# A change to a kernel

A Trainium2 kernel in raw Bass. Each change is traced through the code before it is run; then its result is given, and at the end why.

## The inputs

From the reference program:

~~~python
kernel_name = 'mk_audio_tower_d1_tok_audfeat1024_r4_648c46'
~~~

The reference program's inputs, by name, type and shape:

~~~text
x: float32 [8, 375, 128]
L0_tok_W: float32 [256, 640]
L0_tok_b: float32 [256]
L0_tok_gamma: float32 [256]
L0_tok_beta: float32 [256]
L0_tok_running_mean: float32 [256]
L0_tok_running_var: float32 [256]
L0_attn_attn_W: float32 [256, 768]
L0_attn_attn_b: float32 [768]
L0_attn_out_W: float32 [256, 256]
L0_attn_out_b: float32 [256]
L0_ffn_gate_w: float32 [16, 256]
L0_ffn_w1: float32 [16, 128, 256]
L0_ffn_w3: float32 [16, 128, 256]
L0_ffn_w2: float32 [16, 256, 128]
L0_ffn_sw1: float32 [128, 256]
L0_ffn_sw3: float32 [128, 256]
L0_ffn_sw2: float32 [256, 128]
~~~

## The kernel

This version passes the check below. Parts that the changes do not touch are left out, as marked.

~~~python
from contextlib import ExitStack
import numpy as np
import concourse.bass as bass
from concourse import mybir
B, T_IN, FEAT = 8, 375, 128
CONTEXT = 5
T = T_IN - (CONTEXT - 1)
D = 256
KC = D // 128
NT = -(-T // 128)
TP = NT * 128
ROWS = [min(128, T - 128 * t) for t in range(NT)]
H, HS = 16, 16
HH = H // 2
GROUPS = H // 4
# ... lines 16 to 25 stand in the diff
REGION = B * T + 128
MAX_TILES = (B * T * TOPK + E * 127) // 128
TILES_OF_ONE = -(-B * T // 128)
DEEP = 8
SHARED = NT * B
BESIDE = NT * (B - 2)
EARLY = 48
assert EARLY % DEEP == 0 and 128 * EARLY <= (B - 2) * T * TOPK - E * 127
LATE = MAX_TILES - EARLY
SLOTS = SHARED + EARLY + LATE
# ... lines 36 to 48 stand in the diff
I32 = mybir.dt.int32
ALU = mybir.AluOpType
# ... lines 51 to 60 stand in the diff
def stages(s):
    return {"F": s + 2 < B, "M": 0 <= s + 1 < B, "E": 0 <= s < B, "R": 0 <= s - 1 < B, "T": s == B - 1}
# ... lines 63 to 70 stand in the diff
                plan[s, name, k] = (i, was and (was[0], was[1], was[2] - s))
                held[i] = (name, k, s + AHEAD[stage])
# ... lines 73 to 79 left out
def build(nc, xT_d, convw_d, vec_d, cols_d, qkb_d, wqkv_d, wo_d, gate_d, w13_d, w2_d, out_d):
    with ExitStack() as ctx:
        def sb(name, shape, dt=F32):
            return ctx.enter_context(nc.sbuf_tensor(name, shape, dt))
        def ps(name):
# ... lines 85 to 91 stand in the diff
        conv_b, gamma, beta, mean, var, out_b = [vec[:, i, :] for i in range(6)]
# ... lines 93 to 97 left out
        qkb = sb("qkb", [128, 2, KC])
# ... lines 99 to 108 left out
        V = [sb(f"V{p}", [128, NT, H, VW]) for p in range(2)]
# ... lines 110 to 112 left out
        nmT = sb("nmT", [PARTS * HH, TP], BF16)
# ... lines 114 to 120 left out
        n2s = [sb(f"n2_{p}", [128, NT, ROW]) for p in range(2)]
        tri_bf = sb("tri_bf", [128, 128], BF16)
        ones_bf = sb("ones_bf", [128, 128], BF16)
        padding = sb("padding", [128, ROW])
# ... lines 125 to 165 left out
        w2 = sb("w2", [128, NE, D])
        early = ExitStack()
        def sbe(name, shape, dt=F32):
# ... lines 169 to 181 stand in the diff
            Qs.append(sbe(f"Qs{p}", [XROWS, H, TP], BF16))
            Ks.append(sbe(f"Ks{p}", [XROWS, H, TP], BF16))
        P = sbe("P", [128, 8, 2, T])
        early.close()
        w13 = sb("w13", [128, KC, NE, 2 * HID])
# ... lines 187 to 193 left out
        yc = sb("yc", [128, GATHERED, TOPK, D])
# ... lines 195 to 200 stand in the diff
        route_const, route_init = sem("route_const"), sem("route_init")
        conv_ready, conv_chain, bn_ready, h_ready = sem("conv_ready"), sem("conv_chain"), sem("bn_ready"), sem("h_ready")
        ln_chain, rstd_ready, n1_ready = sem("ln_chain"), sem("rstd_ready"), sem("n1_ready")
        n1t_ready, qk_ready, p1_ready = sem("n1t_ready"), sem("qk_ready"), sem("p1_ready")
        p2_done, parts_ready = sem("p2_done"), sem("parts_ready")
        qk_stored = [sem(f"qk_stored{i}") for i in range(2)]
        stack_in = [sem(f"stack_in{i}") for i in range(2)]
        v_mm_ready = sem("v_mm_ready")
        mxa_ready, mxb_ready, mxa_done, mxb_done = sem("mxa_ready"), sem("mxb_ready"), sem("mxa_done"), sem("mxb_done")
        nm_chain, nmt_ready, = sem("nm_chain"), sem("nmt_ready")
        nmax_in = [sem(f"nmax_in{i}") for i in range(2)]
        ex_ready, exp_done, masked = sem("ex_ready"), sem("exp_done"), sem("masked")
        pv_ready, raw_ready, rawt_ready, rden_ready = sem("pv_ready"), sem("raw_ready"), sem("rawt_ready"), sem("rden_ready")
        ott_ready, out_ready = sem("ott_ready"), sem("out_ready")
        ln2_chain, rstd2_ready, n2_ready, shared_sent = sem("ln2_chain"), sem("rstd2_ready"), sem("n2_ready"), sem("shared_sent")
        resid_ready, waited = sem("resid_ready"), sem("waited")
        w_in = sem("w_in")
        n2t_ready, logits_ready, ranks_ready = sem("n2t_ready"), sem("logits_ready"), sem("ranks_ready")
        rt_chain, chosen_ready, margin_ready, e4_ready = sem("rt_chain"), sem("chosen_ready"), sem("margin_ready"), sem("e4_ready")
        position_ready, rows_sent, late_sent, pad_const, pad_sent, tail_sent = sem("position_ready"), sem("rows_sent"), sem("late_sent"), sem("pad_const"), sem("pad_sent"), sem("tail_sent")
        tb_chain, counted, table_ready = sem("tb_chain"), sem("counted"), sem("table_ready")
# ... lines 222 to 231 left out
        evac = {name: sem(f"{name}_evacuated") for name in PER_BATCH}
        def wait(eng, s, value):
            if not isinstance(value, int) or value > 0:
                eng.wait_ge(s, value)
        def wait_apart(eng, s, value):
            wait(eng, s, value)
            if not isinstance(value, int):
                eng.sem_inc(waited, 1)
# ... lines 240 to 253 left out
        def before(j):
            return 1 if j < TIGHT else 2
        def table_place(k, late):
# ... lines 257 to 275 stand in the diff
                    sp.wait_ge(v_mm_ready, NT * B)
                    sp.wait_ge(parts_ready, 4 * B)
                    sp.wait_ge(resid_ready, NT * B)
                    for half in range(2):
# ... lines 280 to 304 stand in the diff
                    store_rows(s - 1)
            def store_rows(b):
                sp.wait_ge(n2_ready, NT * (b + 1))
                for t in range(NT):
                    row = 128 * (NT * b + t)
                    sp.dma_start(expert_rows[row:row + 128, 0:D], n2s[b % 2][:, t, 0:D]).then_inc(shared_sent, 16)
            sp.wait_ge(pad_const, 5)
            sp.dma_start(expert_rows[NE * REGION:NE * REGION + 128], padding[:]).then_inc(pad_sent, 16)
            sp.dma_start(results[TOPK * B * T:], padding[0:TOPK * (128 - ROWS[-1]), 0:D]).then_inc(tail_sent, 16)
            steps(sp, step)
            slot_regs = [sp.alloc_register(f"row{u}") for u in range(DEEP)]
            region_regs = [sp.alloc_register(f"region{e}") for e in range(E)]
            sp.wait_ge(pad_sent, 16)
            sp.wait_ge(shared_sent, 16 * BESIDE)
            sp.wait_ge(ex_ready, H * (B - 1))
            sp.wait_ge(masked, H * (B - 1))
            def load_slot(j):
                kind, n = ORDER[j]
                u = j % DEEP
                if j >= DEEP:
                    sp.wait_ge(rowt_ready, j - DEEP + 1)
                    wait(sp, place_ready, experts_before(j - DEEP + 1))
                if kind == "shared":
                    sp.dma_start(rows[:, u, 0:D], expert_rows[128 * n:128 * (n + 1), 0:D]).then_inc(rows_in[u], 16)
                    return
                if n % DEEP == 0:
                    many = min(DEEP, EARLY + LATE - n)
                    sp.load(slot_regs[0:many], slot_row_i[0:1, n:n + many])
                row = sp.snap(slot_regs[n % DEEP], min_val=0, max_val=NE * REGION)
                sp.dma_start(rows[:, u, :], expert_rows[bass.ds(row, 128)]).then_inc(rows_in[u], 16)
            def pad_region(e):
                row = sp.snap(region_regs[e], min_val=0, max_val=NE * REGION)
                sp.dma_start(expert_rows[bass.ds(row, 128)], padding[:]).then_inc(pad_sent, 16)
            first_pad = LAST_ROUTE + 2 * DEEP + 4
            for j in range(SLOTS):
                if j == DEEP:
                    store_rows(B - 2)
                if ORDER[j] == ("expert", 0):
                    sp.wait_ge(table_ready, 2)
# ... lines 344 to 349 left out
                if first_pad <= j < first_pad + E // 2:
                    pad_region(2 * (j - first_pad))
                    pad_region(2 * (j - first_pad) + 1)
                if ORDER[j] == ("shared", BESIDE):
                    sp.wait_ge(shared_sent, 16 * SHARED)
                if ORDER[j] == ("expert", EARLY):
                    sp.wait_ge(table_ready, 4)
                    sp.wait_ge(pad_sent, 16 * (E + 1))
                    sp.wait_ge(late_sent, 16 * NT * TOPK * 2)
                load_slot(j)
# ... lines 360 to 375 left out
        def _(pe):
# ... lines 377 to 422 left out
            def step(s, p, F, M, X, R):
                f, m = s + 2, s + 1
                def bank(name, k):
                    b, was = plan(s, name, k)
# ... lines 427 to 442 stand in the diff
                    pe.matmul(mx[:, 1, 128:384], q[0:SROWS, h, 128:256], k[0:SROWS, h, 0:256], start=False, stop=True,
                              skip_group_check=True).then_inc(mxb_ready, 1)
# ... lines 445 to 488 left out
                def project_qk(u):
                    w = bank("qk", u)
                    half, qk = u // 2, u % 2
# ... lines 492 to 501 stand in the diff
                    w = bank("v", t)
                    for c in range(KC):
# ... lines 504 to 510 stand in the diff
                        mm = pe.transpose(w.bitcast(BF16)[0:PARTS * HH, 128 * t:128 * (t + 1)],
                                          nm_parts[:, t, :, :].rearrange("p a h -> p (a h)"), ident_bf[:])
                    mm.then_inc(nmt_ready, 1)
# ... lines 514 to 528 left out
                def fold_bias():
                    pe.wait_ge(const_in, 16 * N_WEIGHTS)
                    pe.wait_ge(dve_const, 2)
                    for c in range(KC):
                        mm = pe.matmul(pv[:, 0, 0:D], vb_col[:, c:c + 1].to_broadcast([128, 128]), wo[:, c, :],
                                       start=(c == 0), stop=(c == KC - 1))
# ... lines 535 to 550 stand in the diff
                        transpose_n2(s, p, h - 2)
                    if X and h == 5:
                        transpose_raw(0)
                    if R and h == 5:
# ... lines 555 to 562 stand in the diff
                        project_qk(h - 10)
                    if R and h == 12:
# ... lines 565 to 567 left out
                    if X and h == 13:
# ... lines 569 to 607 stand in the diff
# ... lines 608 to 672 left out
            def slot(j):
                if j + 1 < SLOTS:
                    transpose_rows(j + 1)
                hidden_units(j)
                if j >= 1:
                    transpose_hidden(j - 1)
# ... lines 679 to 685 stand in the diff
# ... lines 686 to 696 left out
        def _(act):
# ... lines 698 to 703 left out
            def step(s, p, F, M, X, R):
                f, m = s + 2, s + 1
                def bank(name, k):
                    return work[:, plan(s, name, k)[0], :]
# ... lines 708 to 720 left out
                def first_part(u):
                    half, qk = u // 2, u % 2
                    if not M and u == 0:
# ... lines 724 to 735 stand in the diff
                        act.wait_ge(pv_ready, GROUPS * (s + 1))
                    if not X and t == 0:
                        act.wait_ge(v_const, 2)
# ... lines 739 to 745 stand in the diff
                                         ACT.Copy).then_inc(evac["mt"], 1)
# ... lines 747 to 749 left out
                if F:
                    wait_apart(act, conv_ready, NT * f)
# ... lines 752 to 762 stand in the diff
                        exponentials(h)
                    if R and 2 <= h < 2 + KC:
                        copy_n2T(s, h - 2)
                    if R and h == 9:
# ... lines 767 to 774 stand in the diff
                        second_part(h - 11)
                    if X and h in (4, 8, 12):
# ... lines 777 to 812 stand in the diff
                wait(act, hid_ready, j - 1)
                nc.scalar.activation(rowsT[:, j % 2, :], rowT_place(j), ACT.Copy).then_inc(rowT_copied, 1)
            def slot(j):
                if j + 1 < SLOTS:
                    copy_rowsT(j + 1)
                act.wait_ge(hid_ready, j + 1)
                wait(act, hidden_ready, j - 1)
                nc.scalar.activation(silu[:, j % 2, :], hid_place(j)[:, 0:HID], ACT.Silu).then_inc(silu_ready, 1)
# ... lines 821 to 828 left out
            for n in range(B * NT):
# ... lines 830 to 833 left out
                if even < ROWS[t]:
                    act.dma_start(out_d[row + even:row + ROWS[t]],
                                  total[even:ROWS[t], n % SUMMED, :]).then_inc(out_sent[n % SUMMED], 16)
        @block.vector
# ... lines 838 to 848 stand in the diff
            dve.wait_ge(dve_const, 2)
            nc.vector.tensor_tensor(bn_shift[:], mean, bn_scale[:], ALU.mult).then_inc(dve_const, 1)
            dve.wait_ge(dve_const, 3)
# ... lines 852 to 862 stand in the diff
            def route_logits(s, p):
                nc.vector.tensor_scalar(n2s[1 - p][:, :, C_PLACE:C_PLACE + TOPK], n2s[1 - p][:, :, C_PLACE:C_PLACE + TOPK], float(2 * TOPK * T), None,
                                        ALU.add).then_inc(rt_chain, 1)
                dve.wait_ge(logits_ready, s)
                nc.vector.tensor_copy(logit[:].rearrange("p t e -> p (t e)"), route_place(s, "lg", 0)[:, 0:NT * E]).then_inc(evac["lg"], 1)
# ... lines 868 to 901 left out
            def route_positions(s, p):
# ... lines 903 to 914 left out
                nc.vector.tensor_reduce(row_f[:], picked[:], AX.X, ALU.add).then_inc(rt_chain, 1)
                after(s, 13)
                wait(dve, rows_sent, 16 * NT * TOPK * min(s - 1, B - 2))
                if s == B:
                    dve.wait_ge(late_sent, 16 * NT * TOPK)
                wait(dve, shared_sent, 16 * NT * (s - 1))
                nc.vector.tensor_copy(row_i[:], row_f[:]).then_inc(position_ready, 1)
            def step(s, p, F, M, X, R):
# ... lines 923 to 929 stand in the diff
                    nc.vector.tensor_reduce(nmax[:, 0, h:h + 1], mx[:, 1, 0:128], AX.X, ALU.max, negate=True)
                    nc.vector.tensor_reduce(nmax[:, 1, h:h + 1], mx[:, 1, 128:384], AX.X, ALU.max, negate=True).then_inc(mxb_done, 1)
# ... lines 932 to 934 left out
                    nc.vector.tensor_tensor(u1[0:ROWS[t], t % 2, :], bank("conv", t)[0:ROWS[t], 0:D], conv_b[0:ROWS[t]],
                                            ALU.add).then_inc(evac["conv"], 1)
# ... lines 937 to 953 left out
                def residue(u):
                    half, qk = u // 2, u % 2
# ... lines 956 to 964 stand in the diff
                    dve.wait_ge(mxb_done, H * m + (half + 1) * HH)
                    wait(dve, nmt_ready, 2 * m + half)
                    nc.vector.tensor_copy(nm_parts[:, :, 0, :], src).then_inc(nm_chain, 1)
                    dve.wait_ge(nm_chain, n + 1)
                    nc.vector.tensor_tensor(nm_res[:], src, nm_parts[:, :, 0, :], ALU.subtract).then_inc(nm_chain, 1)
                    dve.wait_ge(nm_chain, n + 2)
                    nc.vector.tensor_copy(nm_parts[:, :, 1, :], nm_res[:]).then_inc(nm_chain, 1)
                    dve.wait_ge(nm_chain, n + 3)
                    nc.vector.tensor_tensor(nm_parts[:, :, 2, :], nm_res[:], nm_parts[:, :, 1, :], ALU.subtract).then_inc(nm_chain, 1)
# ... lines 974 to 994 left out
                def ln2_norm(t):
                    r, n = ROWS[t], NT * s + t
                    dve.wait_ge(rstd2_ready, n + 1)
                    nc.vector.tensor_scalar(n2s[p][0:r, t, 0:D], resid[0:r, bass.ds(n, 1), :].rearrange("p a d -> p (a d)"),
                                            mv2[0:r, t, 0:1], rstd2[0:r, t:t + 1],
                                            ALU.subtract, ALU.mult).then_inc(n2_ready, 1)
                beside = s == B - 1
# ... lines 1002 to 1012 stand in the diff
                        route_top(s, p)
                    if R and h == 8:
# ... lines 1015 to 1027 left out
                    if F and 4 <= h < 7:
# ... lines 1029 to 1036 stand in the diff
                        residue(h - 10)
                    if X and h == 13:
# ... lines 1039 to 1070 stand in the diff
                n, w = 9 * late, table_place(k, late)
# ... lines 1072 to 1143 left out
            def slot(j):
                if j >= 1:
                    copy_hiddenT(j - 1)
                gated(j)
                if j >= 2:
                    scale(j - 2)
                if j + 1 < SLOTS and ORDER[j + 1][0] == "expert":
                    places(j + 1)
# ... lines 1152 to 1193 left out
        def _(pool):
# ... lines 1195 to 1239 left out
            def step(s, p, F, M, X, R):
# ... lines 1241 to 1260 left out
                def inverse_deviation(t, chain, moments, out, n, ready):
                    pool.wait_ge(chain, 3 * n + 3)
                    nc.gpsimd.tensor_tensor(out[0:ROWS[t], t:t + 1], moments[0:ROWS[t], t, 1:2], neg_half[0:ROWS[t]],
                                            ALU.pow).then_inc(ready, 1)
# ... lines 1265 to 1271 stand in the diff
                if late:
# ... lines 1273 to 1330 left out
    w13 = np.concatenate([np.concatenate([np.asarray(L0_ffn_sw1), np.asarray(L0_ffn_sw3)], 0)[None],
                          np.concatenate([np.asarray(L0_ffn_w1), np.asarray(L0_ffn_w3)], 1)], 0)
    w2 = np.concatenate([np.asarray(L0_ffn_sw2)[None], np.asarray(L0_ffn_w2)], 0)
# ... lines 1334 to 1353 left out
~~~

## The check

Each version is built for the chip and then run in the instruction-level simulator with its race detector on. The run must end, and the outputs must be finite and agree with the reference within bounds. A version can fail by a data race, a semaphore race, a deadlock, NaN or inf, wrong values, a read of memory that it has not written, or a refusal by the build. The simulator fills memory that was never written with NaN and refuses most reads of bytes that still belong to an earlier tile.

## Change 1, to the kernel above

~~~diff
--- before.py
+++ after.py
@@ -16,10 +16,13 @@
 PARTS = 3
 Q_PART = [0, 0, 0, 1, 1, 2]
 K_PART = [0, 1, 2, 0, 1, 0]
+Q_RUNS = [(3, 0, 0), (2, 1, 3 * HS), (1, 2, 5 * HS)]
+K_RUNS = [(3, 0), (2, 3 * HS), (1, 5 * HS)]
+LOADS = sum(copies for copies, _, _ in Q_RUNS) + len(K_RUNS)
 SROWS = HS * len(Q_PART)
 XROWS = SROWS + PARTS
 E, HID, TOPK = 16, 128, 4
-N_WEIGHTS = 4
+N_WEIGHTS = 2
 NE = E + 1
 C_EXPERT, C_WEIGHT, C_PLACE, C_OUTSIDE = D, D + TOPK, D + 2 * TOPK, D + 3 * TOPK
 ROW = D + 3 * TOPK + 1
@@ -36,13 +39,17 @@
 ORDER = ([("shared", n) for n in range(BESIDE)] + [("expert", n) for n in range(EARLY)]
          + [("shared", n) for n in range(BESIDE, SHARED)] + [("expert", n) for n in range(EARLY, EARLY + LATE)])
 EXPERT_SLOTS = [j for j in range(SLOTS) if ORDER[j][0] == "expert"]
-TIGHT = 24
+FIRST_BESIDE = 6
+AFTER_HEADS = H - FIRST_BESIDE
+TIGHT = AFTER_HEADS + 10
 LAST_ROUTE = TIGHT + 1
 EPS = 1e-5
 NEG = -1.0e30
 ROUTE_OPS = 13
 GATHERED, SUMMED = 8, 6
 VW = 32
+LEAD = 11
+FIRST_MAXIMA = H + NT + 1 - LEAD
 F32 = mybir.dt.float32
 BF16 = mybir.dt.bfloat16
 U32 = mybir.dt.uint32
@@ -51,10 +58,11 @@
 ACT = mybir.ActivationFunctionType
 AX = mybir.AxisListType
 WORK = ([("tb", 0, "T"), ("conv", 0, "F"), ("tb", 1, "T"), ("rt", 0, "R"), ("conv", 1, "F"), ("rt", 1, "R"), ("conv", 2, "F"), ("tb", 2, "T"),
-         ("onorm", 0, "E"), ("lg", 0, "R")]
-        + [("n1t", t, "F") for t in range(NT)] + [("mt", 0, "M"), ("onorm", 1, "E"), ("qk", 0, "F"), ("qk", 1, "F"), ("rk", 0, "R"), ("onorm", 2, "E"), ("qk", 2, "F"),
-           ("qk", 3, "F"), ("onorm", 3, "E"), ("v", 0, "F"), ("ot", 0, "E"), ("ot", 1, "E"), ("mt", 1, "M")]
-        + [("out", t, "E") for t in range(NT)] + [("v", 1, "F"), ("v", 2, "F")])
+         ("onorm", 0, "E"), ("lg", 0, "R"), ("n1t", 0, "F"), ("mt", 1, "E"), ("n1t", 1, "F"), ("n1t", 2, "F"), ("onorm", 1, "E"), ("qk", 0, "F"),
+         ("qk", 1, "F"), ("rk", 0, "R"), ("mt", 0, "M"), ("onorm", 2, "E"), ("qk", 2, "F"), ("qk", 3, "F"), ("onorm", 3, "E"), ("v", 0, "F"),
+         ("ot", 0, "E"), ("ot", 1, "E")] + [("out", t, "E") for t in range(NT)] + [("v", 1, "F"), ("v", 2, "F")])
+FIRST_WORK = ([("conv", t, "F") for t in range(NT)] + [("n1t", t, "F") for t in range(NT)] + [("qk", u, "F") for u in range(4)]
+              + [("v", 0, "F"), ("v", 1, "F"), ("mt", 0, "M"), ("v", 2, "F")])
 PER_BATCH = {"conv": NT, "n1t": NT, "qk": 4, "v": NT, "onorm": GROUPS, "ot": KC, "mt": 2, "out": NT,
              "rt": KC, "lg": 1, "rk": 1, "tb": 3}
 AHEAD = {"F": 2, "M": 1, "E": 0, "R": -1, "T": 1 - B}
@@ -63,8 +71,9 @@
 def work_plan():
     plan, held = {}, [None, None]
     for s in range(-2, B):
-        n = sum(stages(s)[stage] for _, _, stage in WORK) % 2
-        for name, k, stage in WORK:
+        units = FIRST_WORK if s < 0 else WORK
+        n = sum(stages(s)[stage] for _, _, stage in units) % 2
+        for name, k, stage in units:
             if stages(s)[stage]:
                 i = n % 2 if s < B - 1 else 0
                 was = held[i]
@@ -85,7 +94,7 @@
             return ctx.enter_context(nc.psum_tensor(name, [128, 2, 512], F32))
         def sem(name):
             return ctx.enter_context(nc.semaphore(name))
-        qk_scratch = nc.dram_tensor("qk_scratch", (2, 2, PARTS, 128, T), BF16, kind="Internal").ap()
+        qk_scratch = nc.dram_tensor("qk_scratch", (2, 2, PARTS, 128, TP), BF16, kind="Internal").ap()
         expert_rows = nc.dram_tensor("expert_rows", (NE * REGION + 128, ROW), F32, kind="Internal").ap()
         results = nc.dram_tensor("results", (TOPK * (B * T + 128 - ROWS[-1]), D), F32, kind="Internal").ap()
         vec = sb("vec", [128, 6, D])
@@ -169,13 +178,14 @@
             return early.enter_context(nc.sbuf_tensor(name, shape, dt))
         convw = sbe("convw", [128, CONTEXT, D])
         wqkv = sbe("wqkv", [128, KC, 3, D])
+        wqk = sbe("wqk", [128, KC, 2, D])
         xT = sbe("xT", [128, T_IN])
         u1 = sbe("u1", [128, 2, D])
         u2 = sbe("u2", [128, 2, D])
         hcur = sbe("hcur", [128, NT, D])
         n1 = sbe("n1", [128, NT, D])
         n1T = sbe("n1T", [128, KC, TP])
-        qkp = sbe("qkp", [128, 2, PARTS, KC, T], BF16)
+        qkp = sbe("qkp", [128, 2, PARTS, KC, TP], BF16)
         r1 = sbe("r1", [128, 2, T])
         Qs, Ks = [], []
         for p in range(2):
@@ -195,6 +205,7 @@
         pair_sum = sb("pair_sum", [128, 2, 2, D])
         choice_sum = sb("choice_sum", [128, SUMMED, D])
         work, ex, mx, pv = ps("work"), ps("ex"), ps("mx"), ps("pv")
+        wqkv_in = sem("wqkv_in")
         const_in, vec_in, pool_const, prep = sem("const_in"), sem("vec_in"), sem("pool_const"), sem("prep")
         v_const, fold_ready, bias_ready, convw_in, pads_ready, var_in, deviation_ready, scale_ready, ones_in = sem("v_const"), sem("fold_ready"), sem("bias_ready"), sem("convw_in"), sem("pads_ready"), sem("var_in"), sem("deviation_ready"), sem("scale_ready"), sem("ones_in")
         dve_const, x_in = sem("dve_const"), sem("x_in")
@@ -257,19 +268,31 @@
             return mx[:, 1, :] if late else work[:, plan(B - 1, "tb", k)[0], :]
         def values_bank(s, g):
             return 0 if s == B - 1 else g % 2
+        def ahead(s, h):
+            return divmod(H * s + h + LEAD, H)
         def steps(eng, step):
             for n in range(-2, B):
                 step(n, n % 2, n + 2 < B, 0 <= n + 1 < B, n >= 0, n >= 1)
+        def stack_rows(stack, row, many, half):
+            return stack[row:row + many, half * HH:(half + 1) * HH, :].rearrange("r h t -> r (h t)")
+        def scratch_rows(half, qk, part, many):
+            return qk_scratch[half, qk, part:part + many].rearrange("a (d h) t -> (a d) (h t)", h=HH)
         block = ctx.enter_context(nc.Block())
         @block.sync
         def _(sp):
             sp.dma_start(cols[:], cols_d).then_inc(var_in, 16)
             sp.dma_start(convw[:], convw_d).then_inc(convw_in, 16)
-            for dst, src in ((wqkv, wqkv_d), (qkb, qkb_d)):
-                sp.dma_start(dst[:], src).then_inc(const_in, 16)
             sp.dma_start(vec[:].rearrange("p a d -> p (a d)"), vec_d.partition_broadcast(128)).then_inc(vec_in, 16)
+            sp.dma_start(wqkv[:], wqkv_d).then_inc(wqkv_in, 16)
+            for d in range(HS):
+                sp.dma_start(qkb[HH * d:HH * (d + 1)], qkb_d[bass.ds(d, HH, step=HS)]).then_inc(wqkv_in, 16)
             for dst, src in ((wo, wo_d), (gate, gate_d)):
                 sp.dma_start(dst[:], src).then_inc(const_in, 16)
+            def send_maxima(b, half):
+                sp.wait_ge(evac["mt"], 2 * b + half + 1)
+                for i in range(PARTS):
+                    sp.dma_start(Qs[b % 2][SROWS + i:SROWS + i + 1, half * HH:(half + 1) * HH, 0:T],
+                                 nmT[i * HH:(i + 1) * HH, 0:T]).then_inc(nmax_in[half], 16)
             def step(s, p, F, M, X, R):
                 f, m = s + 2, s + 1
                 if s == B - 2:
@@ -280,25 +303,30 @@
                         sp.wait_ge(qk_stored[half], 16 * B)
                     for c in range(KC):
                         sp.dma_start(w13[:, c], w13_d[:, c]).then_inc(w_in, 16)
+                if X:
+                    send_maxima(s, 1)
+                if M and not F:
+                    send_maxima(m, 0)
                 for half in range(2):
-                    if M:
-                        wait_apart(sp, evac["mt"], 2 * m + half + 1)
-                        for i in range(PARTS):
-                            sp.dma_start(Qs[1 - p][SROWS + i:SROWS + i + 1, half * HH:(half + 1) * HH, 0:T],
-                                         nmT[i * HH:(i + 1) * HH, 0:T]).then_inc(nmax_in[half], 16)
                     if F:
+                        if f == 0:
+                            sp.wait_ge(pads_ready, 1)
                         wait_apart(sp, parts_ready, 4 * f + 2 * half + 2)
-                        wait_apart(sp, stack_in[half], 16 * 12 * f)
+                        wait_apart(sp, stack_in[half], 16 * LOADS * f)
                         sp.dma_start(qk_scratch[half].rearrange("q a p t -> p q a t"),
                                      qkp[:, :, :, half, :]).then_inc(qk_stored[half], 16)
                         if X:
                             wait_apart(sp, ex_ready, H * s + (half + 1) * HH)
                         wait_apart(sp, qk_stored[half], 16 * (f + 1))
-                        for qk, (stack, part) in enumerate(((Qs, Q_PART), (Ks, K_PART))):
-                            for c in range(len(part)):
-                                sp.dma_start(stack[p][HS * c:HS * (c + 1), half * HH:(half + 1) * HH, 0:T],
-                                             qk_scratch[half, qk, part[c]].rearrange("(h d) t -> d h t", d=HS)
-                                             ).then_inc(stack_in[half], 16)
+                        for copies, part, row in Q_RUNS:
+                            for c in range(copies):
+                                sp.dma_start(stack_rows(Qs[p], row + HS * c, HS, half),
+                                             scratch_rows(half, 0, part, 1)).then_inc(stack_in[half], 16)
+                        for parts, row in K_RUNS:
+                            sp.dma_start(stack_rows(Ks[p], row, HS * parts, half),
+                                         scratch_rows(half, 1, 0, parts)).then_inc(stack_in[half], 16)
+                    if M and F and half == (0 if X else 1):
+                        send_maxima(m, 0)
                 if s == 0:
                     sp.dma_start(w2[:], w2_d).then_inc(w_in, 16)
                 if R and s < B - 1:
@@ -427,16 +455,14 @@
                     if was is not None:
                         wait(pe, evac[was[0]], PER_BATCH[was[0]] * (s + was[2]) + was[1] + 1)
                     return work[:, b, :]
-                def maxima_scores_a(h):
+                def maxima_scores(m, h):
                     if h % HH == 0:
-                        pe.wait_ge(stack_in[h // HH], 16 * 12 * (m + 1))
-                    q, k = Qs[1 - p], Ks[1 - p]
+                        pe.wait_ge(stack_in[h // HH], 16 * LOADS * (m + 1))
+                    q, k = Qs[m % 2], Ks[m % 2]
                     wait(pe, mxa_done, H * m + h)
                     pe.matmul(mx[:, 0, 256:T], ident_bf[:], mask_bf[:, 0, 0:T - 256], start=True, stop=False, skip_group_check=True)
                     pe.matmul(mx[:, 0, 0:T], q[0:SROWS, h, 256:TP], k[0:SROWS, h, 0:T], start=False, stop=True,
                               skip_group_check=True).then_inc(mxa_ready, 1)
-                def maxima_scores_b(h):
-                    q, k = Qs[1 - p], Ks[1 - p]
                     wait(pe, mxb_done, H * m + h)
                     pe.matmul(mx[:, 1, :].rearrange("p (a c) -> p a c", a=2)[:, :, 0:128], ident_bf[:], mask_bf[:], start=True, stop=False, skip_group_check=True)
                     pe.matmul(mx[:, 1, 0:128], q[0:SROWS, h, 0:128], k[0:SROWS, h, 0:128], start=False, stop=False, skip_group_check=True)
@@ -492,10 +518,9 @@
                     if u == 0:
                         pe.wait_ge(evac["n1t"], NT * (f + 1))
                     if u == 0 and not M:
-                        pe.wait_ge(const_in, 16 * N_WEIGHTS)
                         pe.wait_ge(prep, 1)
                     for c in range(KC):
-                        mm = pe.matmul(w[:, 0:T], wqkv[:, c, qk, 128 * half:128 * (half + 1)], n1T[:, c, 0:T],
+                        mm = pe.matmul(w[:, 0:T], wqk[:, c, qk, 128 * half:128 * (half + 1)], n1T[:, c, 0:T],
                                        start=(c == 0), stop=(c == KC - 1))
                     mm.then_inc(qk_ready, 1)
                 def project_v(t):
@@ -504,7 +529,7 @@
                         mm = pe.matmul(w[0:ROWS[t], 0:D], n1T[:, c, 128 * t:128 * t + ROWS[t]], wqkv[:, c, 2, :],
                                        start=(c == 0), stop=(c == KC - 1))
                     mm.then_inc(v_mm_ready, 1)
-                def transpose_maxima(half):
+                def transpose_maxima(m, half):
                     w = bank("mt", half)
                     pe.wait_ge(nm_chain, 8 * m + 4 * half + 4)
                     for t in range(NT):
@@ -535,16 +560,14 @@
                     mm.then_inc(fold_ready, 1)
                 beside = s == B - 1
                 for h in range(H):
-                    if F and not M and h == 5:
-                        fold_bias()
                     if beside and h in (0, 2, 4):
                         slots_table(h // 2, 0)
-                    if M:
-                        maxima_scores_a(h)
                     if X:
                         exp_scores(h)
-                    if M:
-                        maxima_scores_b(h)
+                        if ahead(s, h)[0] < B:
+                            maxima_scores(*ahead(s, h))
+                    if s == -1 and h >= FIRST_MAXIMA:
+                        maxima_scores(0, h - FIRST_MAXIMA)
                     if F and 2 <= h < 5:
                         conv(h - 2)
                     if R and 2 <= h < 2 + KC:
@@ -555,8 +578,10 @@
                         gate_logits(s)
                     if F and 6 <= h < 9:
                         transpose_n1(h - 6)
-                    if M and h == 9:
-                        transpose_maxima(0)
+                    if X and h == H - LEAD + 1:
+                        transpose_maxima(s, 1)
+                    if X and M and h == H - LEAD + HH + 1:
+                        transpose_maxima(m, 0)
                     if X and h == 9:
                         transpose_raw(1)
                     if F and h in (10, 11):
@@ -569,39 +594,46 @@
                         transpose_raw(2)
                     if F and h == 14:
                         project_qk(2)
-                    if beside and h == 1:
+                    if beside and h == FIRST_BESIDE - 1:
                         pe.wait_ge(w_in, 16 * 3)
                         transpose_rows(0)
-                    if beside and h >= 2:
-                        slot(h - 2)
+                    if beside and h >= FIRST_BESIDE:
+                        slot(h - FIRST_BESIDE)
                 if F:
                     project_qk(3)
+                if F and not M:
+                    fold_bias()
                 if beside:
-                    slot(H - 2)
+                    slot(AFTER_HEADS)
                 if X:
                     weigh_values(3)
                 if beside:
-                    slot(H - 1)
+                    slot(AFTER_HEADS + 1)
                 if X:
                     transpose_raw(3)
-                if F:
+                if F and s == -1:
+                    for n in range(NT):
+                        maxima_scores(0, H - FIRST_MAXIMA + n)
+                        project_v(n)
+                        if n == 1:
+                            transpose_maxima(0, 0)
+                    maxima_scores(0, H - FIRST_MAXIMA + NT)
+                elif F:
                     project_v(0)
                 if beside:
-                    slot(H)
+                    slot(AFTER_HEADS + 2)
                 if X:
                     transpose_o(0)
                 if beside:
-                    slot(H + 1)
+                    slot(AFTER_HEADS + 3)
                 if X:
                     transpose_o(1)
-                if M:
-                    transpose_maxima(1)
                 if X:
                     for t in range(NT):
                         if beside:
-                            slot(H + 2 + t)
+                            slot(AFTER_HEADS + 4 + t)
                         project_out(t)
-                if F:
+                if F and s != -1:
                     project_v(1)
                     project_v(2)
             def slots_table(k, late):
@@ -679,7 +711,7 @@
                 if j >= 2:
                     expert_out(j - 2)
             steps(pe, step)
-            for j in range(H + 2 + NT, SLOTS):
+            for j in range(AFTER_HEADS + 4 + NT, SLOTS):
                 slot(j)
                 n = j - LAST_ROUTE
                 if 0 <= n < KC:
@@ -724,12 +756,12 @@
                         act.wait_ge(prep, 1)
                     act.wait_ge(qk_ready, 4 * f + u + 1)
                     wait(act, qk_stored[half], 16 * f)
-                    nc.scalar.activation(qkp[:, qk, 0, half, :], bank("qk", u)[:, 0:T], ACT.Identity,
+                    nc.scalar.activation(qkp[:, qk, 0, half, 0:T], bank("qk", u)[:, 0:T], ACT.Identity,
                                          bias=qkb[:, qk, half:half + 1]).then_inc(p1_ready, 1)
                 def second_part(u):
                     half, qk = u // 2, u % 2
                     act.wait_ge(evac["qk"], 4 * f + u + 1)
-                    nc.scalar.activation(qkp[:, qk, 1, half, :], r1[:, u % 2, :], ACT.Copy).then_inc(p2_done, 1)
+                    nc.scalar.activation(qkp[:, qk, 1, half, 0:T], r1[:, u % 2, :], ACT.Copy).then_inc(p2_done, 1)
                 def values(t):
                     act.wait_ge(v_mm_ready, NT * f + t + 1)
                     if X and t == 0:
@@ -739,7 +771,7 @@
                     r = ROWS[t]
                     nc.scalar.activation(V[p][0:r, t, :, 0:HS], bank("v", t)[0:r, 0:D].rearrange("p (h d) -> p h d", h=H),
                                          ACT.Copy).then_inc(evac["v"], 1)
-                def copy_maxima(half):
+                def copy_maxima(m, half):
                     act.wait_ge(nmt_ready, 2 * m + half + 1)
                     wait(act, nmax_in[1 - half], 16 * PARTS * (m + half))
                     nc.scalar.activation(nmT[:, 0:T], bank("mt", half).bitcast(BF16)[0:PARTS * HH, 0:T],
@@ -752,11 +784,19 @@
                     act.dma_start(xT[:], xT_d[bass.ds(f, 1)].rearrange("a p t -> (a p) t")).then_inc(x_in, 16)
                 if F and not M:
                     act.wait_ge(route_const, 3)
-                    act.wait_ge(pads_ready, 4)
+                    act.wait_ge(pads_ready, 3)
                     for stack in Ks:
                         for i in range(SROWS, XROWS):
                             act.dma_start(stack[i:i + 1, :, :].rearrange("p h (c n) -> p (h c) n", n=128),
                                           ones_bf[0:H * NT, :]).then_inc(ones_in, 16)
+                if F and not M:
+                    act.wait_ge(wqkv_in, 16 * (1 + HS))
+                    for c in range(KC):
+                        for qk in range(2):
+                            nc.scalar.activation(wqk[:, c, qk, :].rearrange("p (a d h) -> p a d h", a=2, d=HS),
+                                                 wqkv[:, c, qk, :].rearrange("p (a h d) -> p a d h", a=2, d=HS), ACT.Copy,
+                                                 scale=1.0 if qk else HS ** -0.5)
+                    nc.scalar.activation(qkb[:, 0, :], qkb[:, 0, :], ACT.Copy, scale=HS ** -0.5).then_inc(prep, 1)
                 beside = s == B - 1
                 for h in range(H):
                     if X:
@@ -767,8 +807,10 @@
                         choice_exponentials(s)
                     if F and 6 <= h < 9:
                         copy_n1T(h - 6)
-                    if M and h == 9:
-                        copy_maxima(0)
+                    if X and h == H - LEAD + 1:
+                        copy_maxima(s, 1)
+                    if X and M and h == H - LEAD + HH + 1:
+                        copy_maxima(m, 0)
                     if F and h in (10, 11):
                         first_part(h - 10)
                     if F and h in (11, 12):
@@ -777,36 +819,37 @@
                         copy_raw(h // 4 - 1)
                     if F and h == 14:
                         first_part(2)
-                    if beside and h == 1:
+                    if beside and h == FIRST_BESIDE - 1:
                         copy_rowsT(0)
-                    if beside and h >= 2:
-                        slot(h - 2)
+                    if beside and h >= FIRST_BESIDE:
+                        slot(h - FIRST_BESIDE)
                 if F:
                     first_part(3)
                     second_part(2)
                     second_part(3)
                 if beside:
-                    slot(H - 2)
+                    slot(AFTER_HEADS)
                 if X:
                     copy_raw(3)
                 if beside:
-                    slot(H - 1)
-                    slot(H)
+                    slot(AFTER_HEADS + 1)
+                    slot(AFTER_HEADS + 2)
                 if F:
                     values(0)
                 if X:
                     copy_oT(0)
                 if beside:
-                    slot(H + 1)
+                    slot(AFTER_HEADS + 3)
                 if X:
                     copy_oT(1)
-                if M:
-                    copy_maxima(1)
                 if beside:
-                    for j in range(H + 2, TIGHT):
+                    for j in range(AFTER_HEADS + 4, TIGHT):
                         slot(j)
                 if F:
                     values(1)
+                if s == -1:
+                    copy_maxima(0, 0)
+                if F:
                     values(2)
             def copy_rowsT(j):
                 act.wait_ge(rowt_ready, j + 1)
@@ -838,11 +881,9 @@
         def _(dve):
             dve.wait_ge(pool_const, 4)
             nc.vector.tensor_copy(ident_bf[:], ident[:]).then_inc(dve_const, 1)
-            for stack in (*Qs, *Ks):
-                nc.vector.memset(stack[:, :, T:TP], 0.0).then_inc(pads_ready, 1)
-            dve.wait_ge(const_in, 16 * N_WEIGHTS)
-            nc.vector.tensor_scalar(wqkv[:, :, 0, :], wqkv[:, :, 0, :], HS ** -0.5, None, ALU.mult)
-            nc.vector.tensor_scalar(qkb[:, 0, :], qkb[:, 0, :], HS ** -0.5, None, ALU.mult).then_inc(prep, 1)
+            nc.vector.memset(qkp[:, :, :, :, T:TP], 0.0).then_inc(pads_ready, 1)
+            for stack in Qs:
+                nc.vector.memset(stack[SROWS:XROWS, :, T:TP], 0.0).then_inc(pads_ready, 1)
             dve.wait_ge(scale_ready, 1)
             dve.wait_ge(vec_in, 16)
             nc.vector.tensor_tensor(bn_scale[:], gamma, pv[:, 0, 0:D], ALU.mult).then_inc(dve_const, 1)
@@ -852,11 +893,6 @@
             nc.vector.tensor_tensor(bn_shift[:], beta, bn_shift[:], ALU.subtract).then_inc(dve_const, 1)
             nc.vector.memset(oT_raw[:, :, T:TP], 1.0)
             nc.vector.memset(n2T[:, :, T:TP], 0.0)
-            for p in range(2):
-                nc.vector.memset(V[p][:], 0.0).then_inc(dve_const, 1)
-            dve.wait_ge(dve_const, 6)
-            for p in range(2):
-                nc.vector.memset(V[p][:, :, :, HS:HS + 1], 1.0).then_inc(v_const, 1)
             dve.wait_ge(route_init, 10)
             def after(s, k):
                 dve.wait_ge(rt_chain, ROUTE_OPS * (s - 1) + k)
@@ -923,7 +959,13 @@
                 f, m = s + 2, s + 1
                 def bank(name, k):
                     return work[:, plan(s, name, k)[0], :]
-                def maxima(h):
+                def clear_values():
+                    for half in range(2):
+                        nc.vector.memset(V[half][:], 0.0).then_inc(dve_const, 1)
+                    dve.wait_ge(dve_const, 6)
+                    for half in range(2):
+                        nc.vector.memset(V[half][:, :, :, HS:HS + 1], 1.0).then_inc(v_const, 1)
+                def maxima(m, h):
                     dve.wait_ge(mxa_ready, H * m + h + 1)
                     nc.vector.tensor_reduce(nmax[:, 2, h:h + 1], mx[:, 0, 0:T], AX.X, ALU.max, negate=True).then_inc(mxa_done, 1)
                     dve.wait_ge(mxb_ready, H * m + h + 1)
@@ -956,9 +998,9 @@
                     dve.wait_ge(p1_ready, 4 * f + u + 1)
                     wait(dve, parts_ready, 4 * f + u - 1)
                     nc.vector.scalar_tensor_tensor(out=r1[:, u % 2, :], in0=bank("qk", u)[:, 0:T], scalar=qkb[:, qk, half:half + 1],
-                                                   in1=qkp[:, qk, 0, half, :], op0=ALU.add, op1=ALU.subtract
+                                                   in1=qkp[:, qk, 0, half, 0:T], op0=ALU.add, op1=ALU.subtract
                                                    ).then_inc(evac["qk"], 1)
-                def split_maxima(half):
+                def split_maxima(m, half):
                     n = 8 * m + 4 * half
                     src = nmax[:, :, half * HH:(half + 1) * HH]
                     dve.wait_ge(mxa_done, H * m + (half + 1) * HH)
@@ -1002,11 +1044,16 @@
                 for h in range(H):
                     if beside and h in (0, 2, 4):
                         slots_table(h // 2, 0)
-                    if F and not M and h == 7:
-                        dve.wait_ge(fold_ready, 1)
-                        nc.vector.tensor_tensor(out_b, out_b, pv[:, 0, 0:D], ALU.add).then_inc(bias_ready, 1)
-                    if M:
-                        maxima(h)
+                    if F and not M and h == 9:
+                        clear_values()
+                    if X and h == H - LEAD:
+                        split_maxima(s, 1)
+                    if X and M and h == H - LEAD + HH:
+                        split_maxima(m, 0)
+                    if X and ahead(s, h)[0] < B:
+                        maxima(*ahead(s, h))
+                    if s == -1 and h >= FIRST_MAXIMA:
+                        maxima(0, h - FIRST_MAXIMA)
                     if R and h == 6:
                         route_logits(s, p)
                     if R and h == 7:
@@ -1029,8 +1076,6 @@
                         ln1_norm(h - 4)
                     if X and h == 5:
                         normalise(0)
-                    if M and h == 8:
-                        split_maxima(0)
                     if X and h == 9:
                         normalise(1)
                     if F and h in (10, 11):
@@ -1039,32 +1084,38 @@
                         normalise(2)
                     if F and h == 14:
                         residue(2)
-                    if beside and h >= 2:
-                        slot(h - 2)
+                    if beside and h >= FIRST_BESIDE:
+                        slot(h - FIRST_BESIDE)
                 if F:
                     residue(3)
-                if M:
-                    split_maxima(1)
+                if F and not M:
+                    dve.wait_ge(fold_ready, 1)
+                    nc.vector.tensor_tensor(out_b, out_b, pv[:, 0, 0:D], ALU.add).then_inc(bias_ready, 1)
+                if s == -1:
+                    for h in range(H - FIRST_MAXIMA, LEAD):
+                        maxima(0, h)
+                        if h == HH - 1:
+                            split_maxima(0, 0)
                 if beside:
-                    slot(H - 2)
-                    slot(H - 1)
+                    slot(AFTER_HEADS)
+                    slot(AFTER_HEADS + 1)
                 if X:
                     normalise(3)
                 if beside:
-                    slot(H)
-                    slot(H + 1)
+                    slot(AFTER_HEADS + 2)
+                    slot(AFTER_HEADS + 3)
                 if X:
                     for t in range(NT):
                         if beside:
-                            slot(H + 2 + t)
+                            slot(AFTER_HEADS + 4 + t)
                         residual(t)
                 if beside:
-                    slot(H + 2 + NT)
+                    slot(AFTER_HEADS + 4 + NT)
                 if X:
                     for t in range(NT):
                         ln2_norm(t)
                 if beside:
-                    for j in range(H + 3 + NT, TIGHT):
+                    for j in range(AFTER_HEADS + 5 + NT, TIGHT):
                         slot(j)
             def slots_table(k, late):
                 many, first = (LATE, EARLY) if late else (EARLY, 0)
@@ -1265,7 +1316,7 @@
                 def parts(u):
                     half, qk, n = u // 2, u % 2, 4 * f + u
                     pool.wait_ge(p2_done, n + 1)
-                    nc.gpsimd.tensor_tensor(qkp[:, qk, 2, half, :], r1[:, u % 2, :], qkp[:, qk, 1, half, :],
+                    nc.gpsimd.tensor_tensor(qkp[:, qk, 2, half, 0:T], r1[:, u % 2, :], qkp[:, qk, 1, half, 0:T],
                                             ALU.subtract).then_inc(parts_ready, 1)
                 late = X and (not isinstance(s, int) or s >= 2)
                 now = R and isinstance(s, int) and s >= B - 1
~~~

### Trace

**1. The hunks in order.**
- Constants: `Q_RUNS`, `K_RUNS`, `LOADS`; `N_WEIGHTS` 4→2; `FIRST_BESIDE = 6`; `LEAD = 11`; `FIRST_MAXIMA`; `TIGHT`.
- `WORK` is reordered, and `FIRST_WORK` plans steps s<0 for the two `work` banks.
- `qk_scratch` and `qkp` widen from T to TP; new `wqk` in the early region; new semaphore `wqkv_in`.
- Sync: `qkb` arrives in 16 DMAs; `send_maxima` is split off; stacks load in runs.
- PE: `maxima_scores(m, h)` runs 11 heads ahead inside the same step; the maxima transposes, `fold_bias` and the slots move.
- ACT: `wqk` and `qkb` scaling with `prep`; `copy_maxima` moves.
- DVE: pad memsets, `clear_values`, maxima, split and slots move.
- Pool: `parts` is sliced to 0:T.

**2. Layout of heads.** `wqk` is written through "(a d h)" from "(a h d)", a=2, d=16, h=8, so column 8d+h of a half holds old column 16h+d. `qkb[8d:8d+8]` comes from rows d, d+16, ..., the same permutation. `scratch_rows` splits 128 as (d h) with h=8, giving 16·many rows of 8·384 elements; `stack_rows` gives the same shape. Q rows 0, 16, 32 take part 0, rows 48, 64 part 1, row 80 part 2; K rows 0–47 take parts 0–2, 48–79 parts 0–1, 80–95 part 0. These equal `Q_PART` and `K_PART`. LOADS = 6+3 = 9, and each half issues nine DMAs. The layout holds.

**3. Who writes columns 371–383?** DVE clears the `qkp` pads (pads_ready 1), and sync waits for 1 at f=0 before the store. Rows 96–98 of both `Qs` are cleared (2, 3); ACT waits for 3 and fills the `Ks` rows 96–98 with ones over the full TP. Rows 0–95 of the stacks get their pads from the scratch. No column stays unwritten.

**4. Scaling and its waits.** ACT waits `wqkv_in` 16·17; one weight DMA plus 16 bias DMAs give 272. `prep` rides on the last activation, and the Trainium skill (PSUM page) calls the ScalarE queue strict FIFO. PE waits `prep` before the first `wqk` matmul, which also covers `wqkv[:, c, 2, :]` in `project_v`. `const_in` now counts `wo` and `gate`, 32, as `fold_bias` expects. `fold_bias` waits `dve_const` 2, after the `bn_scale` read of `pv`. These close.

**5. Space and overlap.** `wqk` adds 4096 bytes and `qkp` 312. `w13` takes 34816 bytes from the early base and ends inside `qkp`; its load waits `v_mm_ready`, `parts_ready` and `qk_stored`, which cover every covered buffer. The whole SBUF total cannot be formed from the printed lines.

**6. The start, s=-1.** FIRST_MAXIMA = 16+3+1-11 = 9. PE issues heads 0–6 at h=9..15, then 7, v0, 8, v1, mt0, 9, v2, 10. `FIRST_WORK` gives v0, v1, mt0, v2. DVE takes heads 7..10 with the split after 7, and ACT does values 0, 1, copy_maxima, values 2. At step 0, h=0, `ahead` gives (0, 11). The sequence joins.

**7. Middle step, s=3: does the PE order match `WORK`?** Head (h+11) mod 16: h=0..4 gives heads 11–15 of batch 3, h=5..15 heads 0–10 of batch 4. DVE splits (3,1) at h=5, PE transposes it at h=6, after n1t0, as planned. mt0 is transposed at h=14, while `transpose_raw(2)` comes at h=13; `WORK` lists mt0 before onorm2. Can a bank be overtaken? With rk in bank i, mt0 is in 1-i, onorm2 in i and qk2 in 1-i. Each bank's own order is rk, onorm2 and mt0, qk2, which PE keeps. Only units of different banks swap, so the `was` waits remain right.

**8. Stack reuse at s=3.** Sync loads batch 5 into `Qs[1]` after `ex_ready` 16·3+8 for half 0. Exponentials of batch 3 follow its maxima on PE, so both readers are done. Exponent head 8 needs `send_maxima(3, 1)`, which sync issues first in step 3 after ACT's h=6 copy. Nothing there waits on a later item.

**9. Last step, s=7.** M and F are false, X and `beside` true. By queue:
- Sync: `if X: send_maxima(s, 1)`, whose first line is `sp.wait_ge(evac["mt"], 2 * b + half + 1)` = 16. Only after `steps(sp, step)` ends does the `for j in range(SLOTS)` loop call `load_slot(0)`, which issues `rows[:, 0, 0:D]` with `rows_in[0]`.
- `evac["mt"]` gets two increments per batch; the 16th is `copy_maxima(7, 1)` on ACT at h = H-LEAD+1 = 6, which waits `nmt_ready` 16.
- `nmt_ready` 16 comes from PE's `transpose_maxima(7, 1)` at h=6.
- PE at h = FIRST_BESIDE-1 = 5 runs `transpose_rows(0)`, which reads slot 0 of `rows`.

Can `transpose_rows(0)` go ahead without sync? Its body is left out, but `load_slot` refills a slot on `rowt_ready`, so this transpose is the consumer of `rows`, and `rows_in[u]` is the only signal of the landed data. It has to wait for it.

**10. The cycle.** PE at h=5 waits for `rows_in[0]`; sync has not issued that DMA because it waits for `evac["mt"]` 16; ACT cannot raise it before PE reaches h=6. ACT has its own link too: `copy_rowsT(0)` at h=5 waits `rowt_ready` 1 and stands before `copy_maxima(s, 1)` at h=6. In the earlier kernel sync's last step had no maxima to send (M false at s=7), and all maxima of batch 7 were done in step 6, so the first `DEEP` slot loads did not depend on PE's progress within step 7. No schedule avoids the new cycle, since each queue is in order.

**11. Other place there.** `transpose_rows(0)` at h=5 precedes the `nm_chain` wait that would show DVE's last read of `mx` finished. Whether `rowT_place(0)` is in `mx` is left out. It would be only possible, and PE's row transpose never starts anyway.

**12. Weighing.** Layout, pads, counts and the bank plan hold. The certain fault is the three-queue cycle in step 7, met on every schedule: the forecast is a hang. What remains uncertain is the unseen body of `transpose_rows` and the SBUF total.

Verdict before the run: it deadlocks (chance of passing: 8 in 100).

### Result

The version failed with a semaphore race.

~~~text
SemaphoreRace: SP (I-386) increments semaphore 155:shared_sent from 240 to 256 and is not ordered after DVE (I-11528)'s wait for it >= 240, which can be met by SP (I-367) (incremented it to 208), SP (I-368) (incremented it to 224), SP (I-369) (incremented it to 240) and also by SP (I-368) (incremented it to 224), SP (I-369) (incremented it to 240) and this update: on hardware the wait may pass after either.
~~~

## Trying a fix

DVE's wait for 240 is `wait(dve, shared_sent, 16 * NT * (s - 1))` at s=6: batches 0–4, fifteen stores. I-386, 240 to 256, is batch 5's first store, issued by sync in step 6. The old sync first waited for `evac["mt"]` 16, behind DVE's end-of-step split. Moving maxima leaves only 14 and 15, the latter behind DVE's h=13 split, likely before `route_positions`; F is false, so `parts_ready` gives no order. Increments 208–240 may be unfinished too. A repair can order each store after the wait or its counted increments; waiting in `store_rows` needs no DVE handshake and serves every call. Steps 9–10's cycle remains behind the race: with the slot loads left behind `send_maxima(7, 1)`, `transpose_rows(0)` and `copy_rowsT(0)` must follow their queues' h=6 maxima work.

~~~diff
--- before.py
+++ after.py
@@ -334,4 +334,5 @@
             def store_rows(b):
                 sp.wait_ge(n2_ready, NT * (b + 1))
+                wait(sp, shared_sent, 16 * NT * b)
                 for t in range(NT):
                     row = 128 * (NT * b + t)
@@ -595,5 +596,5 @@
                     if F and h == 14:
                         project_qk(2)
-                    if beside and h == FIRST_BESIDE - 1:
+                    if beside and h == FIRST_BESIDE:
                         pe.wait_ge(w_in, 16 * 3)
                         transpose_rows(0)
@@ -820,5 +821,5 @@
                     if F and h == 14:
                         first_part(2)
-                    if beside and h == FIRST_BESIDE - 1:
+                    if beside and h == FIRST_BESIDE:
                         copy_rowsT(0)
                     if beside and h >= FIRST_BESIDE:
~~~

For batch 5 sync now waits for 240, exactly all fifteen earlier stores, so the increment to 256 follows every increment DVE counted; batch 0 skips the wait. In step 7, PE and ACT finish `evac["mt"]` 16 before needing row slot 0, and sync can reach its loads. The row transpose also follows the `nm_chain` wait. The risk is a left-out wait or memory overlap in step 7, which the first run may never have reached. Chance of passing: 77 in 100.

The patched version passed the check.

The run confirms that the race is gone and that step 7 completes; the patched version was not run on a chip. The patch cures the race. It gives up overlap between successive batches' stores and runs the first row transpose and its copy one head later. The hunks were not tested apart, so the cycle is not proven by a run. Placing `route_positions` after the h=13 split was a guess at left-out lines.

## Why change 1 failed

The rule is in the message and on the Trainium skill's DMA page: DMAs in flight that share a semaphore can fill each other's count. An increment that a wait did not count is safe if it is ordered after the wait, or after the increments that the wait counted. In the passing kernel the first of these held in step 6, through the maxima split at the end of DVE's step.

`n2_ready` gives no such order, because 18 is reached in step 5. A chip can be harmed: `ln2_norm` in step 6 overwrites `n2s[0]` while a batch 4 store may still read it (not run).

The second rule concerns in-order queues: an item must not stand before the step that its own input waits for. The slot loads stand behind `send_maxima(7, 1)`, so their first reader has to follow that batch's last maxima transpose and copy.

The trace in hindsight. No step visited `shared_sent`. Step 8 ended "Nothing there waits on a later item" and looked only for deadlock and stack reuse; the moved `wait_apart(sp, evac["mt"], 2 * m + half + 1)` was never asked what else it ordered. The check to make is a list of SP's waits at s=6, the one step with M but not F, followed by `store_rows(5)`, against DVE's wait on the same counter. For s below 6, `parts_ready` 4f+4, behind `residue(3)`, still gives the order.

The cycle in steps 9 and 10 follows from the printed order and is likely real, but it was not run alone: the race in step 6 comes earlier, and the patched version mends both. Step 12 was false in ranking that hang first.

To carry over. When a wait moves or drops to a lower count, list every later increment on that queue it used to hold back, and check each step where the stage flags differ, against waits on a DMA semaphore shared by successive batches.
